# A change to a kernel

A Trainium2 kernel in raw Bass for eight cores. Each change is traced through the code before it is run; then its result is given, and at the end why.

## The inputs

From the reference program:

~~~python
kernel_name = 'mk_seq_postln_d1_jaxref_2048_cf7bdc'
def setup_inputs(seed: int = 0):
    np.random.seed(seed)
    _w = jnp.asarray
    def _L0_attn_setup():
        import jax, jax.numpy as jnp
        import numpy as np
        B, S, D = (2, 2048, 2048)
        H, HD = (16, 128)
        SCALE = 1.0 / np.sqrt(HD)
        key = jax.random.key(seed)
        ks = jax.random.split(key, 5)
        return {'Q_input': jax.random.normal(ks[0], (B, S, D), dtype=jnp.float32), 'Wq': jax.random.normal(ks[1], (D, H * HD), dtype=jnp.float32) * D ** (-0.5), 'Wk': jax.random.normal(ks[2], (D, HD), dtype=jnp.float32) * D ** (-0.5), 'Wv': jax.random.normal(ks[3], (D, HD), dtype=jnp.float32) * D ** (-0.5), 'Wo': jax.random.normal(ks[4], (H * HD, D), dtype=jnp.float32) * (H * HD) ** (-0.5)}
    _L0_attn_in = _L0_attn_setup()
    def _L0_ffn_setup():
        import jax, jax.numpy as jnp
        import numpy as np
        DIM_IN = 2048
        DIM_HIDDEN = 8192
        key = jax.random.key(seed)
        k_x, k_g, k_u, k_d = jax.random.split(key, 4)
        s_in = 1.0 / np.sqrt(DIM_IN)
        s_hid = 1.0 / np.sqrt(DIM_HIDDEN)
        x = jax.random.normal(k_x, (4, 2048, DIM_IN), dtype=jnp.float32)
        w_gate = jax.random.uniform(k_g, (DIM_HIDDEN, DIM_IN), jnp.float32, -s_in, s_in)
        w_up = jax.random.uniform(k_u, (DIM_HIDDEN, DIM_IN), jnp.float32, -s_in, s_in)
        w_down = jax.random.uniform(k_d, (DIM_IN, DIM_HIDDEN), jnp.float32, -s_hid, s_hid)
        return {'x': x, 'w_gate': w_gate, 'w_up': w_up, 'w_down': w_down}
    _L0_ffn_in = _L0_ffn_setup()
    _d = {
        "L0_attn_Q_input": _L0_attn_in["Q_input"],
        "L0_attn_Wq": _L0_attn_in["Wq"],
        "L0_attn_Wk": _L0_attn_in["Wk"],
        "L0_attn_Wv": _L0_attn_in["Wv"],
        "L0_attn_Wo": _L0_attn_in["Wo"],
        "L0_ffn_w_gate": _L0_ffn_in["w_gate"],
        "L0_ffn_w_up": _L0_ffn_in["w_up"],
        "L0_ffn_w_down": _L0_ffn_in["w_down"],
    }
    _x0 = _d["L0_attn_Q_input"]
    _d["L0_attn_Q_input"] = jax.random.normal(jax.random.fold_in(jax.random.key(seed), 1), (4, 4096, 2048), dtype=_x0.dtype)
    del _x0
    return _d
~~~

## The kernel

This version passes the check below.

~~~python
import numpy as np
import concourse.bass as bass
import concourse.mybir as mybir
from contextlib import ExitStack
F32 = mybir.dt.float32
BF16 = mybir.dt.bfloat16
I32 = mybir.dt.int32
AF = mybir.ActivationFunctionType
ALU = mybir.AluOpType
AP = bass.AP
D = 2048
T = 2048
KT = 16
H = 16
NB = 4
NPAIR = 1024
PSLOT = 10
VW = 130
Q3_AT = 5
RING = 4
NUNIT = 96
SCALE = float(1.0 / np.sqrt(128.0))
EPS = 1e-5
MAGIC = 1597463007.0
CHUNKS = [0, 1, 4, 2, 5, 3, 6, 7]
SEM_NAMES = [
    "d_hn0", "d_hn1", "d_ht", "d_hl", "d_wk", "d_wv",
    "d_wq0", "d_wq1", "d_wq2", "d_wq3", "d_wq4", "d_wq5", "d_wq6", "d_wq7",
    "d_wq8", "d_wq9", "d_wq10", "d_wq11", "d_wq12", "d_wq13", "d_wq14", "d_wq15",
    "d_xa0", "d_xa1", "d_xa2", "d_xa3",
    "d_xt00", "d_xt01", "d_xt10", "d_xt11", "d_xt20", "d_xt21",
    "d_x0", "d_x1", "d_x2", "d_x3", "d_y1f0", "d_y1f1", "d_y1f2", "d_y1f3", "d_y1b",
    "d_y1T0", "d_y1T1", "d_y1T2", "d_y1T3",
    "d_w0", "d_w1", "d_w2", "d_w3",
    "d_r20", "d_r21", "d_r22", "d_r23", "d_r24", "d_r25", "d_r26", "d_r27",
    "d_out0", "d_out1", "d_out2", "d_out3", "d_out4", "d_out5", "d_out6", "d_out7",
    "d_outl",
    "s_init", "s_k", "s_kf", "s_v", "s_vn", "s_q", "s_qf",
    "s_st", "s_exp", "s_pv", "s_rcp", "s_hn",
    "s_wo", "s_r1v", "s_bn", "s_ag", "s_nw", "s_sd1", "s_rr1", "s_nm1", "s_y1", "s_y1b",
    "s_gate", "s_up", "s_silu", "s_gated", "s_du", "s_down", "s_r2v",
    "s_bn2", "s_ag2", "s_sd", "s_rr", "s_rst2", "s_y2", "s_y2d",
]
def wo_slot(gp):
    gg, o = divmod(gp - 267, 16)
    if gg < 0 or o == 15:
        return gg, ()
    return gg, (0, 1) if o == 0 else (o + 1,)
def q_slot(gp):
    f, o = divmod(gp - 8, 16)
    if f < 0 or f > 15 or o == 15:
        return f, ()
    return f, (0, 1) if o == 0 else (o + 1,)
def last_pairs(gp):
    idx, p = divmod(gp, 16)
    if idx == 0 or p < 2:
        return (gp - 2,) if gp >= 2 else ()
    if p < Q3_AT:
        return ()
    k = 2 * (p - Q3_AT)
    if k > p - 2:
        return (gp - 2,)
    return tuple(idx * 16 + c for c in (k, k + 1) if c <= p - 2)
def build():
    nc = bass.Bass("TRN2", target_bir_lowering=False)
    xt_h = nc.dram_tensor("xt_h", [8 * 128, KT * 512], F32, kind="ExternalInput")
    xn_h = nc.dram_tensor("xn_h", [T, D], F32, kind="ExternalInput")
    wkv_h = nc.dram_tensor("wkv_h", [128, KT * 256], F32, kind="ExternalInput")
    wq_h = nc.dram_tensor("wq_h", [16 * 128, KT * 128], F32, kind="ExternalInput")
    wo_h = nc.dram_tensor("wo_h", [16 * 128, D], F32, kind="ExternalInput")
    wf_h = nc.dram_tensor("wf_h", [NUNIT * 128, 4096], F32, kind="ExternalInput")
    ho_hbm = nc.dram_tensor("ho_hbm", [64 * 512, 128], BF16, kind="Internal")
    y1f_hbm = nc.dram_tensor("y1f_hbm", [T, D], F32, kind="Internal")
    y1b_hbm = nc.dram_tensor("y1b_hbm", [T, D], BF16, kind="Internal")
    y_h = nc.dram_tensor("y_h", [T, D], F32, kind="ExternalOutput")
    with ExitStack() as ctx:
        E = ctx.enter_context
        QHY = E(nc.sbuf_tensor("QHY", [128, 32768], BF16))
        WB = E(nc.sbuf_tensor("WB", [128, 32768], BF16))
        KV = E(nc.sbuf_tensor("KV", [128, 4096 + 32 * VW], BF16))
        PX = E(nc.sbuf_tensor("PX", [128, 28672], BF16))
        SR = E(nc.sbuf_tensor("SR", [128, 512], F32))
        RC = E(nc.sbuf_tensor("RC", [128, 512], F32))
        RCP = E(nc.sbuf_tensor("RCP", [128, 8], F32))
        BN1 = E(nc.sbuf_tensor("BN1", [128, 24], F32))
        MV1 = E(nc.sbuf_tensor("MV1", [128, 2], F32))
        BN2 = E(nc.sbuf_tensor("BN2", [128, 192], F32))
        MV2 = E(nc.sbuf_tensor("MV2", [128, 16], F32))
        RS1 = E(nc.sbuf_tensor("RS1", [128, 1], F32))
        RS2 = E(nc.sbuf_tensor("RS2", [128, 8], F32))
        SD2 = E(nc.sbuf_tensor("SD2", [128, 8], F32))
        EPT = E(nc.sbuf_tensor("EPT", [128, 1], F32))
        SD1 = E(nc.sbuf_tensor("SD1", [128, 1], F32))
        NM1 = E(nc.sbuf_tensor("NM1", [128, 1], F32))
        NM2 = E(nc.sbuf_tensor("NM2", [128, 8], F32))
        NVE = E(nc.sbuf_tensor("NVE", [128, 8], F32))
        NTI = E(nc.sbuf_tensor("NTI", [128, 8], I32))
        NTT = E(nc.sbuf_tensor("NTT", [128, 8], F32))
        stA = E(nc.psum_tensor("stA", [128, 1024], F32))
        stB = E(nc.psum_tensor("stB", [128, 1024], F32))
        ho0 = E(nc.psum_tensor("ho0", [128, 512], F32))
        ho1 = E(nc.psum_tensor("ho1", [128, 512], F32))
        hoC = E(nc.psum_tensor("hoC", [128, 512], F32))
        wop = E(nc.psum_tensor("wop", [128, 512], F32))
        S = {n: E(nc.semaphore(n)) for n in SEM_NAMES}
        PXf = PX[:, :].bitcast(F32)
        WBf = WB[:, :].bitcast(F32)
        st2 = (stA, stB)
        ho2 = (ho0, ho1)
        bank = (stA[:, 0:512], stA[:, 512:1024], stB[:, 0:512], stB[:, 512:1024],
                ho0[:, :], ho1[:, :], hoC[:, :], wop[:, :])
        hn = (SR[:, :].bitcast(BF16)[:, 0:512], RC[:, :].bitcast(BF16)[:, 0:512])
        silub = (SR[:, :], RC[:, :])
        def xc(slot, i):
            return PX[:, slot * 8192 + i * 512: slot * 8192 + (i + 1) * 512]
        def wkv(i, v):
            return PX[:, 24576 + v * 2048 + i * 128: 24576 + v * 2048 + (i + 1) * 128]
        def wq(f, i):
            return WB[:, f * 2048 + i * 128: f * 2048 + (i + 1) * 128]
        def wo(f, a, b):
            return WB[:, f * 2048 + a: f * 2048 + b]
        def qhy(f, a, b):
            return QHY[:, f * 2048 + a: f * 2048 + b]
        def kt_ap(t):
            return KV[:, t * 128:(t + 1) * 128]
        def vn_ap(t):
            return KV[:, 4096 + t * VW: 4096 + t * VW + 129]
        def pt_ap(gp, sub, qt):
            a = (gp % PSLOT) * 1024 + sub * 512 + qt * 128
            return PX[:, a:a + 128]
        def r1(row, a, b):
            o = 5120 + (row % 4) * 2048
            return PXf[:, o + a:o + b]
        Y1B = PX[:, 26624:28672]
        def unit(n, a, b):
            o = (n % RING) * 4096
            return PX[:, o + a:o + b]
        def gated(j, a, b):
            if j < 8:
                return KV[:, j * 1024 + a: j * 1024 + b]
            return PX[:, 18432 + (j - 8) * 1024 + a: 18432 + (j - 8) * 1024 + b]
        def r2(tt, a, b):
            return WBf[:, tt * 2048 + a: tt * 2048 + b]
        block = E(nc.Block())
        @block.gpsimd
        def _(e):
            e.dma_start(PX[:, 24576:26624], wkv_h[:, 0:2048]).then_inc(S["d_wk"], 16)
            for qr in range(4):
                e.dma_start(PX[:, qr * 2048:(qr + 1) * 2048],
                            xt_h[0:128, qr * 2048:(qr + 1) * 2048]
                            ).then_inc(S["d_xa%d" % qr], 16)
            e.dma_start(PX[:, 26624:28672], wkv_h[:, 2048:4096]).then_inc(S["d_wv"], 16)
            for f in range(16):
                e.dma_start(WB[:, f * 2048:(f + 1) * 2048],
                            wq_h[f * 128:(f + 1) * 128, :]).then_inc(S["d_wq%d" % f], 16)
            for ci, c in enumerate(CHUNKS):
                slot = ci % 3
                if ci == 0:
                    continue
                if ci >= 3:
                    if CHUNKS[ci - 3] < 3:
                        e.wait_ge(S["s_q"], 16 * (CHUNKS[ci - 3] + 1))
                    else:
                        e.wait_ge(S["s_v"], ci - 2)
                for hf in range(2):
                    e.dma_start(PX[:, slot * 8192 + hf * 4096: slot * 8192 + (hf + 1) * 4096],
                                xt_h[c * 128:(c + 1) * 128, hf * 4096:(hf + 1) * 4096]
                                ).then_inc(S["d_xt%d%d" % (slot, hf)], 16)
            for idx in range(64):
                e.wait_ge(S["s_hn"], 2 * (idx + 1))
                e.dma_start(AP(ho_hbm, idx * 65536, [[128, 128], [16384, 4], [1, 128]]),
                            hn[idx % 2].rearrange("p (a b) -> p a b", a=4)
                            ).then_inc(S["d_hn%d" % (idx % 2)], 16)
                if idx < 16:
                    e.wait_ge(S["s_q"], 48 + idx + 1)
                    e.dma_start(WB[:, idx * 2048:(idx + 1) * 2048],
                                wo_h[idx * 128:(idx + 1) * 128, :]
                                ).then_inc(S["d_wq%d" % idx], 16)
            for n in range(2 * NUNIT):
                if n == 0:
                    e.wait_ge(S["s_pv"], NPAIR)
                    e.wait_ge(S["d_hl"], 64)
                if n == 2:
                    e.wait_ge(S["d_y1f0"], 64)
                if n == 3:
                    e.wait_ge(S["d_y1f1"], 64)
                if n >= RING:
                    qq, r = divmod(n - RING, 24)
                    if r < 16:
                        e.wait_ge(S["s_up"], (qq * 16 + r + 1) * 2)
                    elif r % 2 == 0:
                        e.wait_ge(S["s_du"], qq * 4 + (r - 16) // 2 + 1)
                    else:
                        e.wait_ge(S["s_down"], (qq * 4 + (r - 16) // 2 + 1) * 8)
                u = n % NUNIT
                e.dma_start(unit(n, 0, 4096), wf_h[u * 128:(u + 1) * 128, :]
                            ).then_inc(S["d_w%d" % (n % RING)], 16)
        @block.sync
        def _(e):
            def turn_heads(lo, hi):
                for idx in range(lo, hi):
                    b, h = divmod(idx, 16)
                    e.wait_ge(S["d_hn%d" % (idx % 2)], 16 * (idx // 2 + 1))
                    e.dma_start(qhy(h, b * 512, (b + 1) * 512),
                                ho_hbm[idx * 512:(idx + 1) * 512, :],
                                transpose=True).then_inc(S["d_ht" if h < 15 else "d_hl"], 16)
            turn_heads(0, 16)
            e.wait_ge(S["s_q"], 64)
            for row in range(4):
                e.dma_start(r1(row, 0, 2048), xn_h[row * 128:(row + 1) * 128, :]
                            ).then_inc(S["d_x%d" % row], 16)
            for row in range(16):
                if row == 0:
                    turn_heads(16, 21)
                elif row < 11:
                    turn_heads(17 + 4 * row, 21 + 4 * row)
                elif row == 11:
                    turn_heads(61, 64)
                e.wait_ge(S["s_y1"], row + 1)
                e.dma_start(y1f_hbm[row * 128:(row + 1) * 128, :], r1(row, 0, 2048)
                            ).then_inc(S["d_y1f%d" % (row % 4)], 16)
                e.wait_ge(S["s_y1b"], row + 1)
                e.dma_start(y1b_hbm[row * 128:(row + 1) * 128, :], Y1B
                            ).then_inc(S["d_y1b"], 16)
                if 1 <= row and row + 3 < 16:
                    e.wait_ge(S["d_y1f%d" % ((row - 1) % 4)], 16 * ((row - 1) // 4 + 1))
                    e.dma_start(r1(row + 3, 0, 2048), xn_h[(row + 3) * 128:(row + 4) * 128, :]
                                ).then_inc(S["d_x%d" % ((row + 3) % 4)], 16)
                if row % 4 == 3:
                    b = row // 4
                    e.wait_ge(S["d_y1b"], 16 * (row + 1))
                    for i in range(KT):
                        e.dma_start(qhy(i, b * 512, (b + 1) * 512),
                                    y1b_hbm[b * 512:(b + 1) * 512, i * 128:(i + 1) * 128],
                                    transpose=True).then_inc(S["d_y1T%d" % b], 16)
            e.wait_ge(S["s_wo"], 48 + 16)
            for k in range(4):
                e.wait_ge(S["d_y1f%d" % k], 64)
            for tt in range(8):
                e.dma_start(r2(tt, 0, 2048), y1f_hbm[tt * 128:(tt + 1) * 128, :]
                            ).then_inc(S["d_r2%d" % tt], 16)
            for tt in range(8):
                e.wait_ge(S["s_y2"], tt + 1)
                e.dma_start(y_h[tt * 128:(tt + 1) * 128, :], r2(tt, 0, 2048)
                            ).then_inc(S["d_out%d" % tt], 16)
            for tt in range(8):
                e.wait_ge(S["d_out%d" % tt], 16)
                e.dma_start(r2(tt, 0, 2048), y1f_hbm[(8 + tt) * 128:(9 + tt) * 128, :]
                            ).then_inc(S["d_r2%d" % tt], 16)
            for tt in range(7):
                e.wait_ge(S["s_y2"], 8 + tt + 1)
                e.dma_start(y_h[(8 + tt) * 128:(9 + tt) * 128, :], r2(tt, 0, 2048)
                            ).then_inc(S["d_out%d" % tt], 16)
            e.wait_ge(S["s_y2d"], 1)
            e.dma_start(y_h[15 * 128:16 * 128, 1024:2048], r2(7, 1024, 2048)
                        ).then_inc(S["d_outl"], 16)
            e.wait_ge(S["s_y2"], 16)
            e.dma_start(y_h[15 * 128:16 * 128, 0:1024], r2(7, 0, 1024)
                        ).then_inc(S["d_out7"], 16)
            for tt in range(8):
                e.wait_ge(S["d_out%d" % tt], 32)
            e.wait_ge(S["d_outl"], 16)
        @block.tensor
        def _(e):
            def qk(gp):
                idx, p = divmod(gp, 16)
                b, h = divmod(idx, 16)
                if gp >= 2:
                    e.wait_ge(S["s_exp"], gp - 1)
                if gp == 768:
                    e.wait_ge(S["s_qf"], 64)
                for sub in range(2):
                    t = 2 * p + sub
                    mm = e.matmul(st2[p % 2][:, sub * 512:(sub + 1) * 512], kt_ap(t),
                                  qhy(h, b * 512, (b + 1) * 512), start=True, stop=True)
                mm.then_inc(S["s_st"], 1)
            e.wait_ge(S["d_wk"], 16)
            for ci, c in enumerate(CHUNKS):
                slot = ci % 3
                if ci >= 1:
                    e.wait_ge(S["s_kf"], ci)
                for i in range(KT):
                    if ci == 0:
                        if i % 4 == 0:
                            e.wait_ge(S["d_xa%d" % (i // 4)], 16)
                    elif i % 8 == 0:
                        e.wait_ge(S["d_xt%d%d" % (slot, i // 8)],
                                  16 * (ci // 3 + (1 if slot else 0)))
                    mm = e.matmul(ho0[:, :], wkv(i, 0), xc(slot, i),
                                  start=(i == 0), stop=(i == KT - 1))
                mm.then_inc(S["s_k"], 1)
                if ci == 7:
                    e.wait_ge(S["s_qf"], 48)
                    for gp in range(2):
                        qk(gp)
                if ci == 0:
                    e.wait_ge(S["d_wv"], 16)
                if ci >= 1:
                    e.wait_ge(S["s_vn"], ci)
                for i in range(KT):
                    for j in range(4):
                        mm = e.matmul(ho1[:, j * 128:(j + 1) * 128],
                                      xc(slot, i)[:, j * 128:(j + 1) * 128], wkv(i, 1),
                                      start=(i == 0 and j == 0), stop=(i == KT - 1),
                                      skip_group_check=True)
                mm.then_inc(S["s_v"], 1)
                if c < 3:
                    for f in range(16):
                        gq = c * 16 + f
                        if c == 0:
                            e.wait_ge(S["d_wq%d" % f], 16)
                        if gq >= 4:
                            e.wait_ge(S["s_qf"], gq - 3)
                        for i in range(KT):
                            mm = e.matmul(bank[gq % 4], wq(f, i), xc(slot, i),
                                          start=(i == 0), stop=(i == KT - 1))
                        mm.then_inc(S["s_q"], 1)
            e.wait_ge(S["s_kf"], 8)
            e.wait_ge(S["s_vn"], 8)
            e.wait_ge(S["s_init"], 1)
            def pv_main(gp):
                idx, p = divmod(gp, 16)
                if p == 0 and idx >= 2:
                    e.wait_ge(S["s_hn"], 2 * (idx - 1))
                for sub in range(2):
                    t = 2 * p + sub
                    for qt in range(3):
                        e.matmul(ho2[idx % 2][:, qt * 129:(qt + 1) * 129],
                                 pt_ap(gp, sub, qt), vn_ap(t),
                                 start=(t == 0 and qt == 0), stop=(t == 31),
                                 skip_group_check=True)
            def pv_last(gp):
                idx, p = divmod(gp, 16)
                if p == 0 and idx >= 1:
                    e.wait_ge(S["s_hn"], 2 * idx)
                for sub in range(2):
                    t = 2 * p + sub
                    mm = e.matmul(hoC[:, 0:129], pt_ap(gp, sub, 3), vn_ap(t),
                                  start=(t == 0), stop=(t == 31))
                mm.then_inc(S["s_pv"], 1)
            def q_mm(f, i):
                if f >= 1 and i == 0:
                    e.wait_ge(S["s_qf"], 48 + f)
                mm = e.matmul(wop[:, :], wq(f, i), xc(2, i),
                              start=(i == 0), stop=(i == KT - 1))
                if i == KT - 1:
                    mm.then_inc(S["s_q"], 1)
            def wo_mm(gg, f):
                row, dc = divmod(gg, 4)
                if gg == 0:
                    e.wait_ge(S["d_wq%d" % f], 32)
                if f == 0:
                    if gg == 0:
                        e.wait_ge(S["s_qf"], 64)
                    if gg % 16 == 0:
                        e.wait_ge(S["d_ht"], 15 * (gg + 16))
                    if gg >= 1:
                        e.wait_ge(S["s_r1v"], gg)
                if f == 15 and gg % 16 == 0:
                    e.wait_ge(S["d_hl"], gg + 16)
                mm = e.matmul(wop[:, :], qhy(f, row * 128, (row + 1) * 128),
                              wo(f, dc * 512, (dc + 1) * 512),
                              start=(f == 0), stop=(f == 15))
                if f == 15:
                    mm.then_inc(S["s_wo"], 1)
            for gp in range(NPAIR):
                idx, p = divmod(gp, 16)
                b, h = divmod(idx, 16)
                if gp >= 2:
                    qk(gp)
                if gp >= 2:
                    pv_main(gp - 2)
                for g3 in last_pairs(gp):
                    pv_last(g3)
                fq, ks = q_slot(gp)
                for i in ks:
                    q_mm(fq, i)
                gg, fs = wo_slot(gp)
                for f in fs:
                    wo_mm(gg, f)
            for gp in (NPAIR - 2, NPAIR - 1):
                e.wait_ge(S["s_exp"], gp + 1)
                pv_main(gp)
                for g3 in last_pairs(gp + 2):
                    pv_last(g3)
            for f in range(6, 16):
                wo_mm(47, f)
            e.wait_ge(S["d_ht"], 16 * 60)
            for qt in range(4):
                for f in range(16):
                    if qt == 0 and f == 15:
                        e.wait_ge(S["d_hl"], 16 * 4)
                    for dc in range(4):
                        bk = (qt % 2) * 4 + dc
                        if f == 0 and qt == 1 and bk == 7:
                            e.wait_ge(S["s_r1v"], 48)
                        if f == 0 and qt >= 2:
                            e.wait_ge(S["s_r1v"], 48 + (qt - 2) * 4 + dc + 1)
                        mm = e.matmul(bank[bk],
                                      qhy(f, 1536 + qt * 128, 1536 + (qt + 1) * 128),
                                      wo(f, dc * 512, (dc + 1) * 512),
                                      start=(f == 0), stop=(f == 15))
                        if f == 15:
                            mm.then_inc(S["s_wo"], 1)
            def down_by_tile(qq):
                n = qq * 24 + 22
                for u in range(2):
                    e.wait_ge(S["d_w%d" % ((n + u) % RING)], 16 * ((n + u) // RING + 1))
                for tt in range(8):
                    e.wait_ge(S["s_r2v"], (qq * 4 + 2) * 8 + tt + 1)
                    for u in range(2):
                        for hh in range(8):
                            mm = e.matmul(bank[tt],
                                          gated(u * 8 + hh, tt * 128, (tt + 1) * 128),
                                          unit(n + u, hh * 512, (hh + 1) * 512),
                                          start=(u == 0 and hh == 0),
                                          stop=(u == 1 and hh == 7))
                        if u == 0 and tt == 7:
                            mm.then_inc(S["s_du"], 1)
                    mm.then_inc(S["s_down"], 1)
            for blk in range(2):
                e.wait_ge(S["d_y1T%d" % (2 * blk)], 256)
                e.wait_ge(S["d_y1T%d" % (2 * blk + 1)], 256)
                for q in range(4):
                    qq = blk * 4 + q
                    for j in range(16):
                        n = qq * 24 + j
                        e.wait_ge(S["d_w%d" % (n % RING)], 16 * (n // RING + 1))
                        for tc in range(2):
                            pi = (qq * 16 + j) * 2 + tc
                            pr = pi % 4
                            if j < 2:
                                if qq == 0:
                                    e.wait_ge(S["s_r1v"], 48 + (12 if pr < 2 else 16))
                                else:
                                    e.wait_ge(S["s_r2v"], (qq - 1) * 32 + 24 + 2 * pr + 2)
                            else:
                                e.wait_ge(S["s_gated"], pi - 3)
                            ta = blk * 1024 + tc * 512
                            for i in range(KT):
                                mm = e.matmul(bank[2 * pr], unit(n, i * 128, (i + 1) * 128),
                                              qhy(i, ta, ta + 512),
                                              start=(i == 0), stop=(i == KT - 1))
                            mm.then_inc(S["s_gate"], 1)
                            for i in range(KT):
                                mm = e.matmul(bank[2 * pr + 1],
                                              unit(n, 2048 + i * 128, 2048 + (i + 1) * 128),
                                              qhy(i, ta, ta + 512),
                                              start=(i == 0), stop=(i == KT - 1))
                            mm.then_inc(S["s_up"], 1)
                    for dc in range(4):
                        if q == 3 and dc == 3:
                            down_by_tile(qq)
                            continue
                        for u in range(2):
                            n = qq * 24 + 16 + dc * 2 + u
                            e.wait_ge(S["d_w%d" % (n % RING)], 16 * (n // RING + 1))
                            if dc == 0:
                                e.wait_ge(S["s_gated"], qq * 32 + 16 * (u + 1))
                            for tt in range(8):
                                if u == 0:
                                    if dc == 0:
                                        e.wait_ge(S["s_gated"], qq * 32 + 28 + tt // 2 + 1)
                                    else:
                                        e.wait_ge(S["s_r2v"], (qq * 4 + dc - 1) * 8 + tt + 1)
                                for hh in range(8):
                                    mm = e.matmul(bank[tt],
                                                  gated(u * 8 + hh, tt * 128, (tt + 1) * 128),
                                                  unit(n, hh * 512, (hh + 1) * 512),
                                                  start=(u == 0 and hh == 0),
                                                  stop=(u == 1 and hh == 7))
                                if u == 1:
                                    mm.then_inc(S["s_down"], 1)
                                elif tt == 7:
                                    mm.then_inc(S["s_du"], 1)
        @block.scalar
        def _(e):
            for gp in range(NPAIR):
                idx, p = divmod(gp, 16)
                e.wait_ge(S["s_st"], gp + 1)
                if gp >= PSLOT:
                    e.wait_ge(S["s_pv"], gp - PSLOT + 1)
                e.activation(PX[:, (gp % PSLOT) * 1024:(gp % PSLOT + 1) * 1024], st2[p % 2][:, :],
                             AF.Exp, scale=SCALE).then_inc(S["s_exp"], 1)
            for qt in range(4):
                row = 12 + qt
                e.wait_ge(S["s_ag"], row + 1)
                e.activation(SD1[:, :], MV1[:, 1:2], AF.Sqrt, bias=EPT[:, :]
                             ).then_inc(S["s_sd1"], 1)
                e.wait_ge(S["s_nm1"], qt + 1)
                e.wait_ge(S["d_y1b"], 16 * row)
                e.activation(Y1B, r1(row, 0, 2048), AF.Identity,
                             scale=RS1[:, :], bias=NM1[:, :]).then_inc(S["s_y1b"], 1)
                e.activation(r1(row, 0, 2048), r1(row, 0, 2048), AF.Identity,
                             scale=RS1[:, :], bias=NM1[:, :]).then_inc(S["s_y1"], 1)
            e.wait_ge(S["d_hn0"], 16 * 32)
            e.wait_ge(S["d_hn1"], 16 * 32)
            for blk in range(2):
                for pl in range(128):
                    pi = blk * 128 + pl
                    e.wait_ge(S["s_gate"], pi + 1)
                    if pi >= 2:
                        e.wait_ge(S["s_gated"], pi - 1)
                    e.activation(silub[pi % 2], bank[2 * (pi % 4)], AF.Silu
                                 ).then_inc(S["s_silu"], 1)
                for tt in range(8):
                    last = blk == 1 and tt == 7
                    e.wait_ge(S["s_ag2"], blk * 8 + tt + 1)
                    e.activation(SD2[:, tt:tt + 1], MV2[:, 2 * tt + 1:2 * tt + 2], AF.Sqrt,
                                 bias=EPT[:, :]).then_inc(S["s_sd"], 1)
                    e.wait_ge(S["s_rst2"], blk * 8 + tt + 1)
                    e.activation(r2(tt, 0, 1024 if last else 2048),
                                 r2(tt, 0, 1024 if last else 2048), AF.Identity,
                                 scale=RS2[:, tt:tt + 1], bias=NM2[:, tt:tt + 1]
                                 ).then_inc(S["s_y2"], 1)
        @block.vector
        def _(e):
            e.memset(AP(KV, 4096 + 128, [[4096 + 32 * VW, 128], [VW, 32]]), 1.0
                     ).then_inc(S["s_init"], 1)
            e.memset(EPT[:, :], EPS).then_inc(S["s_init"], 1)
            nw = [0]
            def newton(var, y, n):
                ve, ti, t = NVE[:, 0:n], NTI[:, 0:n], NTT[:, 0:n]
                e.tensor_scalar(ve, var, EPS, None, ALU.add).then_inc(S["s_nw"], 1)
                nw[0] += 1
                e.wait_ge(S["s_nw"], nw[0])
                e.tensor_scalar(ti, ve.bitcast(I32), 1, None, ALU.logical_shift_right
                                ).then_inc(S["s_nw"], 1)
                nw[0] += 1
                e.wait_ge(S["s_nw"], nw[0])
                e.tensor_scalar(y.bitcast(I32), ti, -1.0, MAGIC, ALU.mult, ALU.add
                                ).then_inc(S["s_nw"], 1)
                nw[0] += 1
                for _ in range(4):
                    e.wait_ge(S["s_nw"], nw[0])
                    e.tensor_tensor(t, y, y, ALU.mult).then_inc(S["s_nw"], 1)
                    nw[0] += 1
                    e.wait_ge(S["s_nw"], nw[0])
                    e.scalar_tensor_tensor(t, t, -0.5, ve, ALU.mult, ALU.mult
                                           ).then_inc(S["s_nw"], 1)
                    nw[0] += 1
                    e.wait_ge(S["s_nw"], nw[0])
                    e.scalar_tensor_tensor(y, t, 1.5, y, ALU.add, ALU.mult
                                           ).then_inc(S["s_nw"], 1)
                    nw[0] += 1
                e.wait_ge(S["s_nw"], nw[0])
            for ci, c in enumerate(CHUNKS):
                e.wait_ge(S["s_k"], ci + 1)
                e.tensor_copy(KV[:, c * 512:(c + 1) * 512], ho0[:, :]).then_inc(S["s_kf"], 1)
                e.wait_ge(S["s_v"], ci + 1)
                e.tensor_copy(AP(KV, 4096 + 4 * c * VW, [[4096 + 32 * VW, 128], [VW, 4], [1, 128]]),
                              AP(ho1, 0, [[512, 128], [128, 4], [1, 128]])
                              ).then_inc(S["s_vn"], 1)
                if c < 3:
                    for f in range(16):
                        gq = c * 16 + f
                        e.wait_ge(S["s_q"], gq + 1)
                        e.tensor_copy(qhy(f, c * 512, (c + 1) * 512), bank[gq % 4]
                                      ).then_inc(S["s_qf"], 1)
            def ln_row(row):
                e.wait_ge(S["s_bn"], 4 * (row + 1))
                if row >= 1:
                    e.wait_ge(S["s_y1"], row)
                e.bn_aggr(MV1[:, :], BN1[:, :]).then_inc(S["s_ag"], 1)
                e.wait_ge(S["s_ag"], row + 1)
                newton(MV1[:, 1:2], RS1[:, :], 1)
                e.tensor_scalar(r1(row, 0, 2048), r1(row, 0, 2048), MV1[:, 0:1], RS1[:, :],
                                ALU.subtract, ALU.mult).then_inc(S["s_y1"], 1)
                if row >= 1:
                    e.wait_ge(S["d_y1b"], 16 * row)
                e.wait_ge(S["s_y1"], row + 1)
                e.tensor_copy(Y1B, r1(row, 0, 2048)).then_inc(S["s_y1b"], 1)
            def wo_evac(gg):
                row, dc = divmod(gg, 4)
                e.wait_ge(S["s_wo"], gg + 1)
                if dc == 0:
                    e.wait_ge(S["d_x%d" % (row % 4)], 16 * (row // 4 + 1))
                a = r1(row, dc * 512, (dc + 1) * 512)
                e.tensor_tensor(a, wop[:, :], a, ALU.add).then_inc(S["s_r1v"], 1)
                e.wait_ge(S["s_r1v"], gg + 1)
                e.bn_stats(BN1[:, dc * 6:(dc + 1) * 6], a).then_inc(S["s_bn"], 1)
                if dc == 3:
                    ln_row(row)
            def ho_norm(idx):
                r0 = 4 * (idx % 2)
                ho = ho2[idx % 2]
                e.wait_ge(S["s_pv"], 16 * (idx + 1))
                e.reciprocal(RCP[:, r0 + 3:r0 + 4], hoC[:, 128:129]).then_inc(S["s_rcp"], 1)
                e.reciprocal(RCP[:, r0:r0 + 3], AP(ho, 128, [[512, 128], [129, 3]])
                             ).then_inc(S["s_rcp"], 1)
                if idx >= 2:
                    e.wait_ge(S["d_hn%d" % (idx % 2)], 16 * (idx // 2))
                e.wait_ge(S["s_rcp"], 2 * idx + 1)
                e.tensor_scalar(hn[idx % 2][:, 384:512], hoC[:, 0:128],
                                RCP[:, r0 + 3:r0 + 4], None, ALU.mult).then_inc(S["s_hn"], 1)
                e.wait_ge(S["s_rcp"], 2 * idx + 2)
                e.tensor_tensor(hn[idx % 2][:, 0:384].rearrange("p (a b) -> p a b", a=3),
                                AP(ho, 0, [[512, 128], [129, 3], [1, 128]]),
                                AP(RCP, r0, [[8, 128], [1, 3], [0, 128]]),
                                ALU.mult).then_inc(S["s_hn"], 1)
            for gp in range(NPAIR):
                idx, p = divmod(gp, 16)
                b, h = divmod(idx, 16)
                if p == 2 and idx >= 1:
                    ho_norm(idx - 1)
                fq, ks = q_slot(gp)
                if ks and ks[-1] == 15:
                    e.wait_ge(S["s_q"], 48 + fq + 1)
                    e.tensor_copy(qhy(fq, 1536, 2048), wop[:, :]).then_inc(S["s_qf"], 1)
                gg, fs = wo_slot(gp)
                if fs and fs[-1] == 15:
                    wo_evac(gg)
            ho_norm(63)
            wo_evac(47)
            for qt in range(4):
                row = 12 + qt
                for dc in range(4):
                    g = qt * 4 + dc
                    e.wait_ge(S["s_wo"], 48 + g + 1)
                    if dc == 0:
                        e.wait_ge(S["d_x%d" % (row % 4)], 16 * (row // 4 + 1))
                    a = r1(row, dc * 512, (dc + 1) * 512)
                    e.tensor_tensor(a, bank[(qt % 2) * 4 + dc], a, ALU.add
                                    ).then_inc(S["s_r1v"], 1)
                    e.wait_ge(S["s_r1v"], 48 + g + 1)
                    e.bn_stats(BN1[:, dc * 6:(dc + 1) * 6], a).then_inc(S["s_bn"], 1)
                e.wait_ge(S["s_bn"], 4 * (row + 1))
                e.wait_ge(S["s_y1"], row)
                e.bn_aggr(MV1[:, :], BN1[:, :]).then_inc(S["s_ag"], 1)
                e.wait_ge(S["s_sd1"], qt + 1)
                e.reciprocal(RS1[:, :], SD1[:, :]).then_inc(S["s_rr1"], 1)
                e.wait_ge(S["s_rr1"], qt + 1)
                e.scalar_tensor_tensor(NM1[:, :], MV1[:, 0:1], -1.0, RS1[:, :],
                                       ALU.mult, ALU.mult).then_inc(S["s_nm1"], 1)
            for blk in range(2):
                for q in range(4):
                    qq = blk * 4 + q
                    if qq >= 1:
                        e.wait_ge(S["s_down"], qq * 32)
                    for j in range(16):
                        for tc in range(2):
                            pi = (qq * 16 + j) * 2 + tc
                            e.wait_ge(S["s_silu"], pi + 1)
                            e.wait_ge(S["s_up"], pi + 1)
                            if pi == 16:
                                for k in range(4):
                                    e.wait_ge(S["d_y1f%d" % k], 64)
                                e.wait_ge(S["s_y1b"], 16)
                            e.tensor_tensor(gated(j, tc * 512, (tc + 1) * 512), silub[pi % 2],
                                            bank[2 * (pi % 4) + 1], ALU.mult
                                            ).then_inc(S["s_gated"], 1)
                    for dc in range(4):
                        for tt in range(8):
                            dn = (qq * 4 + dc) * 8 + tt
                            e.wait_ge(S["s_down"], dn + 1)
                            if q == 0 and dc == 0:
                                e.wait_ge(S["d_r2%d" % tt], 16 * (blk + 1))
                            a = r2(tt, dc * 512, (dc + 1) * 512)
                            e.tensor_tensor(a, bank[tt], a, ALU.add).then_inc(S["s_r2v"], 1)
                            if q == 3:
                                e.wait_ge(S["s_r2v"], dn + 1)
                                o = (tt * 4 + dc) * 6
                                e.bn_stats(BN2[:, o:o + 6], a).then_inc(S["s_bn2"], 1)
                            if q == 3 and dc == 3:
                                e.wait_ge(S["s_bn2"], blk * 32 + 24 + tt + 1)
                                e.bn_aggr(MV2[:, 2 * tt:2 * tt + 2], BN2[:, tt * 24:(tt + 1) * 24]
                                          ).then_inc(S["s_ag2"], 1)
                            if q == 3 and dc == 3:
                                k = blk * 8 + tt + 1
                                e.wait_ge(S["s_sd"], k)
                                e.reciprocal(RS2[:, tt:tt + 1], SD2[:, tt:tt + 1]
                                             ).then_inc(S["s_rr"], 1)
                                e.wait_ge(S["s_rr"], k)
                                e.scalar_tensor_tensor(NM2[:, tt:tt + 1], MV2[:, 2 * tt:2 * tt + 1],
                                                       -1.0, RS2[:, tt:tt + 1], ALU.mult, ALU.mult
                                                       ).then_inc(S["s_rst2"], 1)
            e.wait_ge(S["s_ag2"], 16)
            e.tensor_scalar(r2(7, 1024, 2048), r2(7, 1024, 2048), MV2[:, 14:15], RS2[:, 7:8],
                            ALU.subtract, ALU.mult).then_inc(S["s_y2d"], 1)
    return nc
def tile_pm(w):
    R, C = w.shape
    n = R // 128
    return np.ascontiguousarray(w.reshape(n, 128, C).transpose(1, 0, 2).reshape(128, n * C))
def make_core_inputs(wq, wk, wv, wo, wg, wu, wd):
    out = {}
    kv = np.stack([wk.reshape(KT, 128, 128), wv.reshape(KT, 128, 128)], axis=0)
    out["wkv_h"] = np.ascontiguousarray(kv.transpose(2, 0, 1, 3).reshape(128, KT * 256))
    out["wq_h"] = np.ascontiguousarray(
        wq.reshape(KT, 128, 16, 128).transpose(2, 1, 0, 3).reshape(16 * 128, KT * 128))
    out["wo_h"] = wo
    gu = np.stack([wg.reshape(4, 16, 128, KT, 128), wu.reshape(4, 16, 128, KT, 128)], axis=2)
    gu = gu.transpose(0, 1, 5, 2, 4, 3).reshape(4, 16, 128, 4096)
    dn = wd.reshape(4, 512, 4, 2, 8, 128).transpose(2, 0, 3, 5, 4, 1).reshape(4, 8, 128, 4096)
    out["wf_h"] = np.ascontiguousarray(
        np.concatenate([gu, dn], axis=1).reshape(NUNIT * 128, 4096))
    return out
def make_xt(xb, half):
    other = 1 - half
    xperm = np.concatenate([xb[half * 2048:(half + 1) * 2048],
                            xb[other * 2048:(other + 1) * 2048]], axis=0)
    return np.ascontiguousarray(
        xperm.reshape(8, 512, KT, 128).transpose(0, 3, 2, 1).reshape(8 * 128, KT * 512))
def kernel(L0_attn_Q_input, L0_attn_Wq, L0_attn_Wk, L0_attn_Wv, L0_attn_Wo,
           L0_ffn_w_gate, L0_ffn_w_up, L0_ffn_w_down):
    from concourse.bass_utils import run_bass_kernel_spmd
    x = np.ascontiguousarray(np.asarray(L0_attn_Q_input, dtype=np.float32))
    wq = np.ascontiguousarray(np.asarray(L0_attn_Wq, dtype=np.float32))
    wk = np.ascontiguousarray(np.asarray(L0_attn_Wk, dtype=np.float32))
    wv = np.ascontiguousarray(np.asarray(L0_attn_Wv, dtype=np.float32))
    wo = np.ascontiguousarray(np.asarray(L0_attn_Wo, dtype=np.float32))
    wg = np.ascontiguousarray(np.asarray(L0_ffn_w_gate, dtype=np.float32))
    wu = np.ascontiguousarray(np.asarray(L0_ffn_w_up, dtype=np.float32))
    wd = np.ascontiguousarray(np.asarray(L0_ffn_w_down, dtype=np.float32))
    shared = make_core_inputs(wq, wk, wv, wo, wg, wu, wd)
    in_maps = []
    for core in range(8):
        b, half = core // 2, core % 2
        m = dict(shared)
        m["xt_h"] = make_xt(x[b], half)
        m["xn_h"] = np.ascontiguousarray(x[b, half * 2048:(half + 1) * 2048])
        in_maps.append(m)
    nc = build()
    res = run_bass_kernel_spmd(nc, in_maps, core_ids=list(range(8)))
    out = np.empty((4, 4096, 2048), dtype=np.float32)
    for core in range(8):
        b, half = core // 2, core % 2
        out[b, half * 2048:(half + 1) * 2048] = np.asarray(
            res.results[core]["y_h"], dtype=np.float32)
    return out
~~~

## The check

Each version is built for the chip and then run in the instruction-level simulator with its race detector on. The run must end, and the outputs must be finite and agree with the reference within bounds. A version can fail by a data race, a semaphore race, a deadlock, NaN or inf, wrong values, a read of memory that it has not written, or a refusal by the build. The simulator fills memory that was never written with NaN and refuses most reads of bytes that still belong to an earlier tile.

## Change 1, to the kernel above

~~~diff
--- before.py
+++ after.py
@@ -23,13 +23,16 @@
 EPS = 1e-5
 MAGIC = 1597463007.0
 CHUNKS = [0, 1, 4, 2, 5, 3, 6, 7]
+LOADS = [1, 4, 7, 2, 5, 3, 6]
+SLOT = {0: 0, 1: 1, 4: 2, 2: 0, 5: 1, 3: 2, 6: 0, 7: 3}
+USE = {1: 1, 4: 1, 7: 1, 2: 1, 5: 2, 3: 2, 6: 2}
 SEM_NAMES = [
     "d_hn0", "d_hn1", "d_ht", "d_hl", "d_wk", "d_wv",
     "d_wq0", "d_wq1", "d_wq2", "d_wq3", "d_wq4", "d_wq5", "d_wq6", "d_wq7",
     "d_wq8", "d_wq9", "d_wq10", "d_wq11", "d_wq12", "d_wq13", "d_wq14", "d_wq15",
     "d_xa0", "d_xa1", "d_xa2", "d_xa3",
-    "d_xt00", "d_xt01", "d_xt10", "d_xt11", "d_xt20", "d_xt21",
-    "d_x0", "d_x1", "d_x2", "d_x3", "d_y1f0", "d_y1f1", "d_y1f2", "d_y1f3", "d_y1b",
+    "d_xt00", "d_xt01", "d_xt10", "d_xt11", "d_xt20", "d_xt21", "d_xt30", "d_xt31",
+    "d_x0", "d_x1", "d_x2", "d_x3", "d_y1f0", "d_y1f1", "d_y1f2", "d_y1f3", "d_y1b", "d_yk0", "d_yk1", "d_yk2", "d_yk3",
     "d_y1T0", "d_y1T1", "d_y1T2", "d_y1T3",
     "d_w0", "d_w1", "d_w2", "d_w3",
     "d_r20", "d_r21", "d_r22", "d_r23", "d_r24", "d_r25", "d_r26", "d_r27",
@@ -112,6 +115,8 @@
         hn = (SR[:, :].bitcast(BF16)[:, 0:512], RC[:, :].bitcast(BF16)[:, 0:512])
         silub = (SR[:, :], RC[:, :])
         def xc(slot, i):
+            if slot == 3:
+                return QHY[:, i * 2048 + 1536:(i + 1) * 2048]
             return PX[:, slot * 8192 + i * 512: slot * 8192 + (i + 1) * 512]
         def wkv(i, v):
             return PX[:, 24576 + v * 2048 + i * 128: 24576 + v * 2048 + (i + 1) * 128]
@@ -132,6 +137,8 @@
             o = 5120 + (row % 4) * 2048
             return PXf[:, o + a:o + b]
         Y1B = PX[:, 26624:28672]
+        def y1k(k):
+            return KV[:, k * 2048:(k + 1) * 2048]
         def unit(n, a, b):
             o = (n % RING) * 4096
             return PX[:, o + a:o + b]
@@ -153,19 +160,20 @@
             for f in range(16):
                 e.dma_start(WB[:, f * 2048:(f + 1) * 2048],
                             wq_h[f * 128:(f + 1) * 128, :]).then_inc(S["d_wq%d" % f], 16)
-            for ci, c in enumerate(CHUNKS):
-                slot = ci % 3
-                if ci == 0:
-                    continue
-                if ci >= 3:
-                    if CHUNKS[ci - 3] < 3:
-                        e.wait_ge(S["s_q"], 16 * (CHUNKS[ci - 3] + 1))
+            for c in LOADS:
+                slot = SLOT[c]
+                if c in (2, 5, 6):
+                    e.wait_ge(S["s_q"], {2: 16, 5: 32, 6: 48}[c])
+                if c == 3:
+                    e.wait_ge(S["s_v"], 3)
+                for hf in range(2):
+                    src = xt_h[c * 128:(c + 1) * 128, hf * 4096:(hf + 1) * 4096]
+                    if slot == 3:
+                        dst = AP(QHY, hf * 16384 + 1536, [[32768, 128], [2048, 8], [1, 512]])
+                        src = src.rearrange("p (i n) -> p i n", i=8)
                     else:
-                        e.wait_ge(S["s_v"], ci - 2)
-                for hf in range(2):
-                    e.dma_start(PX[:, slot * 8192 + hf * 4096: slot * 8192 + (hf + 1) * 4096],
-                                xt_h[c * 128:(c + 1) * 128, hf * 4096:(hf + 1) * 4096]
-                                ).then_inc(S["d_xt%d%d" % (slot, hf)], 16)
+                        dst = PX[:, slot * 8192 + hf * 4096: slot * 8192 + (hf + 1) * 4096]
+                    e.dma_start(dst, src).then_inc(S["d_xt%d%d" % (slot, hf)], 16)
             for idx in range(64):
                 e.wait_ge(S["s_hn"], 2 * (idx + 1))
                 e.dma_start(AP(ho_hbm, idx * 65536, [[128, 128], [16384, 4], [1, 128]]),
@@ -209,12 +217,17 @@
             for row in range(4):
                 e.dma_start(r1(row, 0, 2048), xn_h[row * 128:(row + 1) * 128, :]
                             ).then_inc(S["d_x%d" % row], 16)
-            for row in range(16):
+            def turn_rows(b):
+                for i in range(KT):
+                    e.dma_start(qhy(i, b * 512, (b + 1) * 512),
+                                y1b_hbm[b * 512:(b + 1) * 512, i * 128:(i + 1) * 128],
+                                transpose=True).then_inc(S["d_y1T%d" % b], 16)
+            for row in range(12):
                 if row == 0:
                     turn_heads(16, 21)
                 elif row < 11:
                     turn_heads(17 + 4 * row, 21 + 4 * row)
-                elif row == 11:
+                else:
                     turn_heads(61, 64)
                 e.wait_ge(S["s_y1"], row + 1)
                 e.dma_start(y1f_hbm[row * 128:(row + 1) * 128, :], r1(row, 0, 2048)
@@ -222,17 +235,28 @@
                 e.wait_ge(S["s_y1b"], row + 1)
                 e.dma_start(y1b_hbm[row * 128:(row + 1) * 128, :], Y1B
                             ).then_inc(S["d_y1b"], 16)
-                if 1 <= row and row + 3 < 16:
+                if row >= 1:
                     e.wait_ge(S["d_y1f%d" % ((row - 1) % 4)], 16 * ((row - 1) // 4 + 1))
                     e.dma_start(r1(row + 3, 0, 2048), xn_h[(row + 3) * 128:(row + 4) * 128, :]
                                 ).then_inc(S["d_x%d" % ((row + 3) % 4)], 16)
-                if row % 4 == 3:
-                    b = row // 4
+                if row in (3, 7):
                     e.wait_ge(S["d_y1b"], 16 * (row + 1))
-                    for i in range(KT):
-                        e.dma_start(qhy(i, b * 512, (b + 1) * 512),
-                                    y1b_hbm[b * 512:(b + 1) * 512, i * 128:(i + 1) * 128],
-                                    transpose=True).then_inc(S["d_y1T%d" % b], 16)
+                    turn_rows(row // 4)
+            e.wait_ge(S["d_y1f3"], 48)
+            e.dma_start(r1(15, 0, 2048), xn_h[15 * 128:16 * 128, :]).then_inc(S["d_x3"], 16)
+            for k in range(4):
+                row = 12 + k
+                e.wait_ge(S["s_y1b"], row + 1)
+                e.dma_start(y1b_hbm[row * 128:(row + 1) * 128, :], y1k(k)
+                            ).then_inc(S["d_yk%d" % k], 16)
+                e.wait_ge(S["s_y1"], row + 1)
+                e.dma_start(y1f_hbm[row * 128:(row + 1) * 128, :], r1(row, 0, 2048)
+                            ).then_inc(S["d_y1f%d" % k], 16)
+            e.wait_ge(S["d_y1b"], 16 * 12)
+            turn_rows(2)
+            for k in range(4):
+                e.wait_ge(S["d_yk%d" % k], 16)
+            turn_rows(3)
             e.wait_ge(S["s_wo"], 48 + 16)
             for k in range(4):
                 e.wait_ge(S["d_y1f%d" % k], 64)
@@ -275,35 +299,42 @@
                                   qhy(h, b * 512, (b + 1) * 512), start=True, stop=True)
                 mm.then_inc(S["s_st"], 1)
             e.wait_ge(S["d_wk"], 16)
+            def k_mm(slot, i):
+                mm = e.matmul(ho0[:, :], wkv(i, 0), xc(slot, i),
+                              start=(i == 0), stop=(i == KT - 1))
+                if i == KT - 1:
+                    mm.then_inc(S["s_k"], 1)
+            def v_mm(slot, i):
+                for j in range(4):
+                    mm = e.matmul(ho1[:, j * 128:(j + 1) * 128],
+                                  xc(slot, i)[:, j * 128:(j + 1) * 128], wkv(i, 1),
+                                  start=(i == 0 and j == 0), stop=(i == KT - 1),
+                                  skip_group_check=True)
+                if i == KT - 1:
+                    mm.then_inc(S["s_v"], 1)
             for ci, c in enumerate(CHUNKS):
-                slot = ci % 3
-                if ci >= 1:
-                    e.wait_ge(S["s_kf"], ci)
-                for i in range(KT):
-                    if ci == 0:
+                slot = SLOT[c]
+                if ci == 0:
+                    for i in range(KT):
                         if i % 4 == 0:
                             e.wait_ge(S["d_xa%d" % (i // 4)], 16)
-                    elif i % 8 == 0:
-                        e.wait_ge(S["d_xt%d%d" % (slot, i // 8)],
-                                  16 * (ci // 3 + (1 if slot else 0)))
-                    mm = e.matmul(ho0[:, :], wkv(i, 0), xc(slot, i),
-                                  start=(i == 0), stop=(i == KT - 1))
-                mm.then_inc(S["s_k"], 1)
-                if ci == 7:
-                    e.wait_ge(S["s_qf"], 48)
-                    for gp in range(2):
-                        qk(gp)
-                if ci == 0:
+                        k_mm(slot, i)
                     e.wait_ge(S["d_wv"], 16)
-                if ci >= 1:
+                    for i in range(KT):
+                        v_mm(slot, i)
+                else:
+                    e.wait_ge(S["s_kf"], ci)
                     e.wait_ge(S["s_vn"], ci)
-                for i in range(KT):
-                    for j in range(4):
-                        mm = e.matmul(ho1[:, j * 128:(j + 1) * 128],
-                                      xc(slot, i)[:, j * 128:(j + 1) * 128], wkv(i, 1),
-                                      start=(i == 0 and j == 0), stop=(i == KT - 1),
-                                      skip_group_check=True)
-                mm.then_inc(S["s_v"], 1)
+                    for hf in range(2):
+                        e.wait_ge(S["d_xt%d%d" % (slot, hf)], 16 * USE[c])
+                        if ci == 7 and hf == 1:
+                            e.wait_ge(S["s_qf"], 48)
+                            for gp in range(2):
+                                qk(gp)
+                        for i in range(8 * hf, 8 * hf + 8):
+                            k_mm(slot, i)
+                        for i in range(8 * hf, 8 * hf + 8):
+                            v_mm(slot, i)
                 if c < 3:
                     for f in range(16):
                         gq = c * 16 + f
@@ -315,13 +346,15 @@
                             mm = e.matmul(bank[gq % 4], wq(f, i), xc(slot, i),
                                           start=(i == 0), stop=(i == KT - 1))
                         mm.then_inc(S["s_q"], 1)
-            e.wait_ge(S["s_kf"], 8)
-            e.wait_ge(S["s_vn"], 8)
             e.wait_ge(S["s_init"], 1)
             def pv_main(gp):
                 idx, p = divmod(gp, 16)
                 if p == 0 and idx >= 2:
                     e.wait_ge(S["s_hn"], 2 * (idx - 1))
+                if gp == 0:
+                    e.wait_ge(S["s_kf"], 8)
+                if gp == 14:
+                    e.wait_ge(S["s_vn"], 8)
                 for sub in range(2):
                     t = 2 * p + sub
                     for qt in range(3):
@@ -482,14 +515,14 @@
                     e.wait_ge(S["s_pv"], gp - PSLOT + 1)
                 e.activation(PX[:, (gp % PSLOT) * 1024:(gp % PSLOT + 1) * 1024], st2[p % 2][:, :],
                              AF.Exp, scale=SCALE).then_inc(S["s_exp"], 1)
+            e.wait_ge(S["s_pv"], NPAIR)
             for qt in range(4):
                 row = 12 + qt
                 e.wait_ge(S["s_ag"], row + 1)
                 e.activation(SD1[:, :], MV1[:, 1:2], AF.Sqrt, bias=EPT[:, :]
                              ).then_inc(S["s_sd1"], 1)
                 e.wait_ge(S["s_nm1"], qt + 1)
-                e.wait_ge(S["d_y1b"], 16 * row)
-                e.activation(Y1B, r1(row, 0, 2048), AF.Identity,
+                e.activation(y1k(qt), r1(row, 0, 2048), AF.Identity,
                              scale=RS1[:, :], bias=NM1[:, :]).then_inc(S["s_y1b"], 1)
                 e.activation(r1(row, 0, 2048), r1(row, 0, 2048), AF.Identity,
                              scale=RS1[:, :], bias=NM1[:, :]).then_inc(S["s_y1"], 1)
@@ -642,6 +675,8 @@
                             pi = (qq * 16 + j) * 2 + tc
                             e.wait_ge(S["s_silu"], pi + 1)
                             e.wait_ge(S["s_up"], pi + 1)
+                            if qq == 0 and tc == 0 and j < 8 and j % 2 == 0:
+                                e.wait_ge(S["d_yk%d" % (j // 2)], 16)
                             if pi == 16:
                                 for k in range(4):
                                     e.wait_ge(S["d_y1f%d" % k], 64)
~~~

### Trace

1. The diff in order.
   - Tables `LOADS`, `SLOT`, `USE`; new semaphores `d_xt30/31` and `d_yk0..3`.
   - `xc(3,i)` = QHY columns i*2048+1536 to (i+1)*2048. `y1k(k)` = KV[k*2048:(k+1)*2048].
   - gpsimd: new load order and waits; chunk 7 goes to QHY.
   - sync: row loop cut to 12, rows 12-15 sent from `y1k`, `turn_rows(2)` moved later.
   - PE: K and V interleaved by half in ho0 and ho1; `qk(0)`, `qk(1)` moved; end waits on `s_kf` and `s_vn` moved into `pv_main`.
   - ACT: `s_pv` wait added, `d_y1b` wait removed, destination `y1k`.
   - DVE: waits on `d_yk` before gated writes.

2. Load waits against use. PE order is 0,1,4,2,5,3,6,7.
   - Chunks 1 (slot 1), 4 (slot 2) and 7 (slot 3) load with no wait, into bytes nobody has used.
   - Chunk 2 into slot 0 waits `s_q` 16: chunk 0's K, V and Q matmuls are done, since the Trainium skill says matmuls complete in program order.
   - Chunk 5 into slot 1 waits `s_q` 32, after chunk 1.
   - Chunk 3 into slot 2 waits `s_v` 3, raised by the last V matmul of ci=2 (chunk 4). Its last K matmul, i=15, comes earlier in the half.
   - Chunk 6 into slot 0 waits `s_q` 48, after chunk 2.
   - Counts: `d_xt10` reaches 16 then 32 and `USE` is 1, 2; slot 2 likewise; slot 0 has chunk 2 at 16 and chunk 6 at 32; slot 3 has 16 only.
   - Each second load is issued only after PE has passed the first count, so one DMA at a time feeds each count. The loader's waits never depend on a later load, so there is no cycle.

3. Chunk 7's shape. `AP(QHY, hf*16384+1536, [[32768,128],[2048,8],[1,512]])`: hf=1 starts at 8*2048+1536, which is `xc(3,8)`. The last element is 16384+1536+7*2048+511 = 32767, inside the row. The source viewed as (8,512) matches i*512 in `xt_h`. It casts F32 to BF16 from gpsimd, as a casting DMA must.

4. Does anything overwrite chunk 7 in QHY before it is read? Q evacuation in the prologue writes c*512 for c<3, so columns below 1536. Columns 1536:2048 get `tensor_copy(qhy(fq,1536,2048), wop)` after `s_q` 49 and up, raised by `q_mm` from gp 8, after chunk 7's matmuls on PE. Head transposes with b=3 come much later. Closed.

5. PSUM with interleaved groups. K is in ho0 and V in ho1, separate banks, so each start clears only its own. At ci>=1 PE waits both `s_kf` ci and `s_vn` ci before either start, so DVE has left both banks. `qk(0)` and `qk(1)` sit between halves of ci=7 and write stA and stB, free since `s_qf` 48. They read kt 0..3 (chunk 0), covered by `s_kf` 7.

6. Exp writes at gp 0 go to PX[0:1024], where chunk 6 lay. `s_st` 1 follows chunk 6's matmuls in PE order. Chunk 7 now reads QHY and `wkv` at 24576 up, while slots end at 10240. Chunk 5's bytes (8192 up) are read at ci=4. Closed.

7. The moved end waits. At gp=2 PE runs `qk(2)`: kt 4, 5, chunk 1, safe. Then `pv_main(0)` waits `s_kf` 8 before writing ho0, which holds chunk 7's K. `qk(14)` with kt 28, 29 comes later. `pv_main(12)` uses chunk 6's V, covered by `s_vn` 7 at ci=7. `pv_main(14)` waits `s_vn` 8 before vn 28, and `pv_last(14)` follows it. ho1 is first written at `pv_main(16)`, later still. DVE needs nothing from PE beyond `s_k` 8 and `s_v` 8, both already issued, so no deadlock.

8. KV as a destination. The last `y1k` ends at 8192; KV holds 4096+32*130 = 8256 columns. ACT waits `s_pv` 1024; that increment comes from `pv_last(1023)`, after `pv_main(1023)` and every `qk`. K and V are dead by then.
   - Gated j<8 writes KV[j*1024 ...]; j=0 and 1 lie in `y1k(0)`, j=6 and 7 in `y1k(3)`. The wait at even j, tc 0 is `d_yk(j//2)` >= 16, ahead of each pair. Closed.

9. sync rows.
   - The loop loads rows 4..14 for row 1..11; then `d_y1f3` 48 (rows 3, 7, 11) precedes the load of row 15. DVE's Y1B copy of row 11 has been passed through `s_y1b` 12, so the slot is free.
   - For row 12 sync waits `s_y1b` 13, then `s_y1` 13; ACT raises them in that order. DVE's next `bn_aggr` waits `s_y1` 13, so no cycle.
   - `d_y1f` totals stay 64 per k, so units 2 and 3 and the pi=16 wait hold.
   - `turn_rows(2)` comes after `d_y1b` 192; `turn_rows(3)` waits all four `d_yk`. Columns 1536:2048 were last read by the Wo matmuls of rows 12-15, complete before row 15 is normalised. Each block still brings `d_y1T` to 256, and all transposes stay on one queue.

10. Does dropping `e.wait_ge(S["d_y1b"], 16 * row)` leave `s_y1b` raised by two engines without order? Increment 12 is DVE's Y1B copy of row 11; increment 13 is ACT's. ACT first waits `s_ag` 13 and `s_nm1` 1, from DVE instructions later in DVE's queue, after DVE's own waits on `s_r1v` 49..52 and `s_bn` 52. The Trainium skill calls VectorE's queue strict FIFO, so the row 11 copy should have finished long before, and sync's wait for 12 is met by DVE's increment. The former DMA wait made this explicit; the order now rests on DVE's own sequence. That is sound, though a stricter detector could object. `s_y1` keeps its wait by DVE on 12.

11. Weighing. Slot reuse, the interleaved banks, the QHY parking and the KV reuse are each closed by a printed wait. The riskiest new access is ACT's write to `y1k` over K and V, closed by `e.wait_ge(S["s_pv"], NPAIR)`, with `d_yk` guarding the later gated writes. The remaining doubt is the mixed-engine count on `s_y1b`. The forecast is a pass.

Verdict before the run: it passes the check (chance of passing: 82 in 100).

### Result

The version passed the check. It also gave the right result on a Trainium2 chip.

## Why change 1 passed

A near version failed with a data race:

~~~text
PsumBankConflict: PSUM bank conflict (core 0): PE WRITE(ho0) and the earlier DVE READ(ho0) both use PSUM bank 4, partitions 0-31, and nothing orders them: the earlier instruction is DVE instruction #65 and engine PE is only synchronized with DVE instructions through #64.
Prior Instruction I-32328 : DVE TensorCopy out=[dt.bfloat16@KV_set+3584:[[8256, 128], [1, 512]]] in=[dt.float32@ho0_set:[[512, 128], [1, 512]]]  update:S[s_kf]++1
[cut]
~~~

From that version to this one:

~~~diff
--- before.py
+++ after.py
@@ -292,6 +292,4 @@
                 if gp >= 2:
                     e.wait_ge(S["s_exp"], gp - 1)
-                if gp == 14:
-                    e.wait_ge(S["s_kf"], 8)
                 if gp == 768:
                     e.wait_ge(S["s_qf"], 64)
@@ -354,4 +352,6 @@
                 if p == 0 and idx >= 2:
                     e.wait_ge(S["s_hn"], 2 * (idx - 1))
+                if gp == 0:
+                    e.wait_ge(S["s_kf"], 8)
                 if gp == 14:
                     e.wait_ge(S["s_vn"], 8)
~~~

The near version broke at ho0, at the hand-over from projection to attention. The change deletes the two end-of-prologue waits, `e.wait_ge(S["s_kf"], 8)` and `e.wait_ge(S["s_vn"], 8)`. The last K product, chunk 7, is still in ho0 until DVE copies it out with `e.tensor_copy(KV[:, c * 512:(c + 1) * 512], ho0[:, :])`. `pv_main(0)`, reached at gp 2 right after `qk(2)`, is the next PE writer of ho0. The wait at `if gp == 0:` in `pv_main` holds it back.

The near version had that wait in `qk` at gp 14, after pv_main(0) to pv_main(11) had already written ho0. Its message fits: the output `KV_set+3584` is 7*512, chunk 7's keys. The printed DVE code issues 2 memsets, 14 K and V copies for the first seven chunks and 48 Q copies, 64 in all, so #65 is chunk 7's K copy. PE had synchronized only through #64, chunk 6's V copy, which `e.wait_ge(S["s_vn"], ci)` at ci 7 covers.

The rule comes from the message and the PSUM page: PE and DVE must be ordered per bank × 32-partition quadrant. The new place also covers `qk(14)`, which needs chunk 7's keys and comes later in PE order. V needs only the wait at gp 14, because chunk 7's V is first read by pv_main(14) and ho1 is first rewritten at pv_main(16).

The trace in hindsight. The forecast was right. Step 7 decided it: it places the `s_kf` 8 wait before the first attention write to ho0 and ahead of `qk(14)`. Step 11 calls ACT's write to `y1k` the riskiest access; the near run shows that the moved `s_kf` wait was at least as delicate, though step 7 had closed it. The pass settles, for the simulator, step 10's doubt that a stricter detector could object to two engines raising `s_y1b`.

To carry over. When an end-of-phase wait is moved into later code, place it before the first instruction that rewrites the PSUM bank it guarded, not only before the first reader of the data copied out.
